# A change to a kernel

A Trainium2 kernel in raw Bass. Each change is traced through the code before it is run; then its result is given, and at the end why.

## The inputs

The reference program's inputs, by name, type and shape:

~~~text
x: float32 [4, 512, 256]
ctx_1024: float32 [4, 512, 256]
L0_ffn_rms_w: float32 [256]
L0_ffn_gate_w: float32 [8, 256]
L0_ffn_W1: float32 [8, 256, 1024]
L0_ffn_b1: float32 [8, 1024]
L0_ffn_W2: float32 [8, 1024, 256]
L0_ffn_b2: float32 [8, 256]
L1_xattn_Wq: float32 [256, 256]
L1_xattn_bq: float32 [256]
L1_xattn_Wk: float32 [256, 256]
L1_xattn_bk: float32 [256]
L1_xattn_Wv: float32 [256, 256]
L1_xattn_bv: float32 [256]
L1_xattn_Wo: float32 [256, 256]
L1_xattn_bo: float32 [256]
L1_ffn_gate_w: float32 [256, 8]
L1_ffn_w1: float32 [8, 256, 1024]
L1_ffn_w2: float32 [8, 1024, 256]
~~~

## The kernel

This version passes the check below. Parts that the changes do not touch are left out, as marked.

~~~python
from contextlib import ExitStack
import concourse.bass as bass
from concourse import mybir
ALU = mybir.AluOpType
ACT = mybir.ActivationFunctionType
AX = mybir.AxisListType
F32 = mybir.dt.float32
F32R = mybir.dt.float32r
BF16 = mybir.dt.bfloat16
I32 = mybir.dt.int32
U32 = mybir.dt.uint32
P = 128
B, T, D = 4, 512, 256
H, HD = 16, 16
E, F = 8, 1024
NT = B * T // P
TB = T // P
DC = D // P
FC = F // P
HG = 4
NG = H // HG
SLOTS = B * NG
STEPS = SLOTS * TB
VW = 32
PAIR = 2
# ... lines 26 to 29 left out
AHEAD = 8
SEL_TILES = B * T // P + E - 1
CAP = 2 * T // E
LN_EPS = 1e-5
RMS_EPS = 1e-6
# ... lines 35 to 38 left out
        self.eng, self.sem, self.n = eng, sem, 0
    def link(self, ins):
        self.n += 1
        ins.then_inc(self.sem, 1)
        self.eng.wait_ge(self.sem, self.n)
# ... lines 44 to 50 left out
def rsqrt(dve, chain, y, x, tmp, scale, eps):
    v, u = tmp
    chain.link(dve.tensor_scalar(v, x, scale, eps, ALU.mult, ALU.add))
    chain.link(dve.tensor_scalar(u.bitcast(I32), v.bitcast(I32), 1, None, ALU.logical_shift_right))
    chain.link(dve.tensor_scalar(y.bitcast(I32), u.bitcast(I32), -1.0, RSQRT_MAGIC, ALU.mult, ALU.add))
    for _ in range(3):
        chain.link(dve.tensor_tensor(u, y, y, ALU.mult))
        chain.link(dve.scalar_tensor_tensor(u, u, -0.5, v, ALU.mult, ALU.mult))
# ... lines 59 to 64 stand in the diff
    if layer == 1:
        n_pieces["q"] = 2
# ... lines 67 to 96 left out
    steps = range(-AHEAD, STEPS + 12)
    index = {}
    for job in first + [job for t in steps for pos in range(2) for job, n in pieces.get((t, pos), []) if n == 0]:
        index[job] = len(index)
# ... lines 101 to 103 left out
def ring_schedule():
    place, owner = {}, []
    for t in range(-AHEAD, STEPS):
        for half in range(2):
            for kind, n in (("s", 2 * t + half), ("m", 2 * (t + AHEAD) + half)):
# ... lines 109 to 114 stand in the diff
    place, owner = ring_schedule()
    norm_kind = "q" if layer == 0 else "qt"
# ... lines 117 to 120 left out
    with ExitStack() as ctx:
        def sb(name, shape, dt):
            return ctx.enter_context(nc.sbuf_tensor(f"a{layer}_{name}", shape, dt))
        def sem(name):
            return m.ctx.enter_context(nc.semaphore(f"a{layer}_{name}"))
# ... lines 126 to 131 left out
        xn = sb("xn", [P, 2, 2, D], F32)
# ... lines 133 to 137 left out
        stats = sb("stats", [P, NT, 6], F32)
        mv = sb("mv", [P, NT, 2], F32)
        rstd = sb("rstd", [P, NT], F32)
        neg_mean = sb("neg_mean", [P, NT], F32)
        tmp = [sb(f"tmp{i}", [P, NT], F32) for i in range(2)]
        if layer == 0:
            ctx_t = sb("ctx_t", [P, 2, DC, T], F32)
            kf = sb("kf", [P, DC, T], F32)
            kst = sb("kst", [P, 2, DC, T], F32R)
            ctx_v = sb("ctx_v", [P, 2, TB, D], F32)
# ... lines 148 to 153 left out
        else:
            wq, wv, wo, bqk, ctx_t = m.wq, m.wv, m.wo, m.bqk, m.ctx_t
            bo = sb("bo_all", [P, D], F32)
            exp_first = sb("exp_first", [P, 1], F32)
# ... lines 158 to 164 stand in the diff
            k_ready = sem("k_ready")
            k_first = sem("k_first")
# ... lines 167 to 178 left out
        stats_done = sem("stats_done")
        xn_ready = sem("xn_ready")
        misc_full = sem("misc_full")
        misc_free = sem("misc_free")
        mx_full = sem("mx_full")
        mx_read = sem("mx_read")
# ... lines 185 to 187 left out
        exp_done = sem("exp_done")
        v_ready = sem("v_ready")
        pv_done = sem("pv_done")
        out_copied = sem("out_copied")
        att_added = sem("att_added")
# ... lines 193 to 204 left out
        def unit(kind, n):
            r = 2 * (place[kind, n] % 3)
            return ring[:, r:r + 2]
# ... lines 208 to 256 left out
        with nc.Block() as block:
            @block.sync
            def _(sp):
# ... lines 260 to 333 left out
                if layer == 0:
                    sp.wait_ge(k_ready, 1)
                    store_keys(sp, 0)
                sp.wait_ge(q_ready, 2)
                for i in range(2):
# ... lines 339 to 344 stand in the diff
                            load_ctx(b)
# ... lines 346 to 348 left out
                    for b in range(1, B):
# ... lines 350 to 355 stand in the diff
                pool.memset(vaug[:, :, :, :, HD:HD + 1], 1.0)
# ... lines 357 to 371 left out
                def keys(b):
                    rotated_keys(pool, chain, b)
                    if b:
                        pool.wait_ge(k_ready, b + 1)
                        store_keys(pool, b)
# ... lines 377 to 417 left out
            def _(pe):
# ... lines 419 to 459 left out
                def keep_awake(n):
                    for _ in range(n):
                        pe.matmul((misc if layer else m.ps_out)[:, 0:P], m.ident[:], m.ident[:], start=True, stop=True)
# ... lines 463 to 468 left out
                def job_a(job, jj):
                    _, b, half = job
# ... lines 471 to 478 left out
                def piece(job, n):
                    if n == 0 and index[job] and not (layer == 1 and job in first):
                        pe.wait_ge(misc_free, index[job])
# ... lines 482 to 484 left out
                def take_unit(kind, n):
# ... lines 486 to 492 stand in the diff
                        return
# ... lines 494 to 505 left out
                    to = take_unit("m", n)
# ... lines 507 to 510 left out
                def scores(n):
# ... lines 512 to 518 left out
                    to = take_unit("s", n)
# ... lines 520 to 523 left out
                def weigh(t, half):
# ... lines 525 to 528 left out
                    cols = slice(half * T // 2, (half + 1) * T // 2)
                    if half == 0:
                        pe.wait_ge(exp_done, 2 * t + 2)
                        if kc == 0:
                            pe.wait_ge(v_ready, b + 1 if layer == 0 else 2 * (b + 1))
# ... lines 534 to 537 left out
                    for h in range(HG):
                        ins = pe.matmul(m.ps_out[VW * h:VW * (h + 1), cols], vaug[:, b % NV, kc, HG * g + h], probs[:, t % 3, h, cols],
# ... lines 540 to 545 stand in the diff
                    for n in range(4):
# ... lines 547 to 550 left out
                if layer == 1:
# ... lines 552 to 555 left out
                    pe.wait_ge(misc_free, len(first))
                    pe.wait_ge(v_ready, 2 * B)
                    pe.wait_ge(bo_ready, 1)
                if layer == 0:
                    keep_awake(30)
                for t in steps:
# ... lines 562 to 567 stand in the diff
            @block.scalar
            def _(act):
                def act_job(job):
                    if job[0] in ("o", "a"):
                        return
                    act.wait_ge(misc_full, index[job] + 1)
                    if job[0] == "m":
# ... lines 575 to 577 left out
                        nc.scalar.copy(max_t[:, s % 2], misc[0:2 * MAX_ROWS]).then_inc(misc_free, 1)
                    elif job[0] == "qt":
                        nc.scalar.copy(xnt[:, job[1] % 2], bank(job)[:].rearrange("p (c t) -> p c t", c=DC)).then_inc(misc_free, 1)
# ... lines 581 to 626 left out
                for t in steps:
# ... lines 628 to 631 left out
                    for half in range(2):
                        n = 2 * t + half
                        if 0 <= t < STEPS:
# ... lines 635 to 637 left out
                            nc.scalar.activation(probs[:, t % 3, 2 * half:2 * half + 2], unit("s", n), ACT.Exp, scale=HD ** -0.5).then_inc(exp_done, 1)
                        if half == 1 and t >= TB and t % TB == 0 and t // TB <= SLOTS:
                            s = t // TB - 1
                            if s >= 2:
                                act.wait_ge(misc_full, index["o", s - 2] + 1)
                            act.wait_ge(pv_done, TB * (s + 1))
                            nc.scalar.copy(out_sb[:, s % 2], m.ps_out[:]).then_inc(out_copied, 1)
                        for job in ended.get((t, half), []):
                            act_job(job)
            @block.vector
# ... lines 648 to 654 stand in the diff
                    chain.link(ins)
                def tile_stats(b0, b1):
                    tiles = range(TB * b0, TB * b1)
                    cols = slice(TB * b0, TB * b1)
                    for i in tiles:
                        if layer == 0:
                            dve.wait_ge(x_in[i // TB], 16)
# ... lines 662 to 712 left out
                else:
                    added(1)
                    tile_stats(1, 2)
                    for i in range(2):
                        dve.wait_ge(misc_free, index["q", i] + 1)
# ... lines 718 to 723 left out
                    dve.tensor_tensor(bo[:], m.ps_out[:, 0:D], m.bo[:], ALU.add).then_inc(bo_ready, 1)
                tile_stats(1 if layer == 0 else 2, B)
                for t in steps:
                    for half in range(2):
# ... lines 728 to 733 stand in the diff
    def kept(name, shape, dt):
        return m.between.enter_context(nc.sbuf_tensor(f"a1_{name}", shape, dt))
    m.ctx_t = kept("ctx_t", [P, B, DC, T], F32)
# ... lines 737 to 740 left out
    with ExitStack() as ctx:
        def sb(name, shape, dt):
            return ctx.enter_context(nc.sbuf_tensor(f"e0_{name}", shape, dt))
# ... lines 744 to 753 stand in the diff
        before = sb("before", [P, E, E], F32)
        tile_no = sb("tile_no", [P, SEL_TILES], F32)
        upper_b = sb("upper_b", [P, P], BF16)
        ones_b = sb("ones_b", [P, P], BF16)
        lane_no = sb("lane_no", [P, P], F32)
        place = sb("place", [P, 1 + SEL_TILES], F32)
# ... lines 760 to 768 stand in the diff
        score = m.score
# ... lines 770 to 777 left out
        which = sb("which", [P, SEL_TILES, E], F32)
# ... lines 779 to 787 left out
        high = sb("high", [P, SEL_TILES], F32)
# ... lines 789 to 796 left out
        ys = sb("ys", [P, 2, D], F32)
        wk = sb("wk", [P, DC, D], F32)
        minus = sb("minus", [P, P], F32R)
# ... lines 800 to 811 stand in the diff
        ranks_full = sem("ranks_full")
# ... lines 813 to 827 left out
        wk_in = sem("wk_in")
# ... lines 829 to 833 left out
        k_rest = sem("k_rest")
# ... lines 835 to 846 stand in the diff
            @block.sync
# ... lines 848 to 856 stand in the diff
                def turn_of_loop(i, ks=range(2)):
# ... lines 858 to 870 left out
            def _(pool):
                def gather(n):
                    if n >= n_tiles:
                        return
# ... lines 875 to 881 stand in the diff
                for n in range(n_tiles):
# ... lines 883 to 886 left out
            def _(act):
                def load_ctx(b):
                    act.dma_start(m.ctx_t[:, b], dram["ctx_t"][b].rearrange("p (c t) -> p c t", c=DC)).then_inc(ctx_in[b], 16)
                def high(u):
                    act.wait_ge(k_full, u + 1)
                    nc.scalar.activation(kst[:, u // DC, 0, u % DC], key_bank(u), ACT.Identity, bias=m.bqk[:, 1, u % DC:u % DC + 1]).then_inc(k_high, 1)
                def low(u):
                    act.wait_ge(k_rest, u + 1)
                    nc.scalar.activation(kst[:, u // DC, 1, u % DC], key_bank(u), ACT.Identity, bias=m.bqk[:, 1, u % DC:u % DC + 1]).then_inc(k_low, 1)
                load_ctx(0)
                act.dma_start(wk[:], dram["wk"]).then_inc(wk_in, 16)
                act.dma_start(m.bqk[:], dram["bqk"]).then_inc(wk_in, 16)
                nc.scalar.activation(minus[:], m.ident[:], ACT.Identity, scale=-1.0)
                for b in range(1, B):
# ... lines 901 to 920 stand in the diff
                high(4)
                for u in range(5, N_KEYS):
                    high(u)
# ... lines 924 to 928 left out
                def turn_of_loop(it, ks=range(2)):
                    for k in ks:
# ... lines 931 to 933 left out
                        for half in range(2):
                            act.wait_ge(h_full, 2 * n + half + 1)
                            for q in range(4):
                                fc = 4 * half + q
                                nc.scalar.activation(hid[:, k, fc], m.ps_st[:, 2 * k + half, q * P:(q + 1) * P], ACT.Silu,
                                                     bias=wts[:, k, w1_cols + FC * D + fc:w1_cols + FC * D + fc + 1]).then_inc(hid_ready, 1)
# ... lines 940 to 942 left out
            def _(pe):
                def keep_awake(n):
                    for _ in range(n):
                        pe.matmul(m.ps_st[:, 3, 0:P], m.ident[:], m.ident[:], start=True, stop=True)
                def keys(u):
# ... lines 948 to 955 stand in the diff
                def keys_rest(u):
# ... lines 957 to 992 stand in the diff
                              onehot_b[:, i:i + 1].to_broadcast([P, NT - 1 - i, E]), start=(i == 0), stop=False, skip_group_check=True)
                pe.matmul(m.ps_misc[:, 0:NT * E], upper_b[:], flat, start=False, stop=True, skip_group_check=True)
# ... lines 995 to 1006 stand in the diff
                def turn(k):
# ... lines 1008 to 1015 stand in the diff
                ins.then_inc(xst_full, 1)
                def turn_of_loop(it, ks=range(2)):
                    for k in ks:
# ... lines 1019 to 1021 left out
                        for half in range(2):
                            wait_from(pe, hid_ready, 8 * n - 12 + 4 * half)
# ... lines 1024 to 1041 left out
                keep_awake(16)
            @block.vector
# ... lines 1044 to 1069 stand in the diff
                chain.link(dve.tensor_reduce(score[:], prob[:], AX.X, ALU.add))
                chain.link(dve.reciprocal(score[:], score[:]))
                chain.link(dve.tensor_tensor(prob[:], prob[:], score[:].unsqueeze(2).to_broadcast([P, NT, E]), ALU.mult))
# ... lines 1073 to 1106 left out
                chain.link(dve.tensor_scalar(high[:], table[:, 1], float(P), -1.0, ALU.mult, ALU.add))
                chain.link(dve.tensor_tensor(token[:], high[:], table[:, 0], ALU.add))
                dve.tensor_scalar(from_row[:], token[:], 0.0, None, ALU.max)
# ... lines 1110 to 1115 stand in the diff
                def turn_of_loop(it, ks=range(2)):
                    for k in ks:
                        n = it * 2 + k
                        if not isinstance(n, int) or n + 1 < n_tiles:
                            dve.wait_ge(xst_full, n + 2)
                            dve.tensor_tensor(xst[:, 1 - k], turned, weight.to_broadcast([P, DC, P]), ALU.mult).then_inc(xst_ready, 1)
                        dve.wait_ge(y_full, n + 1)
                        wait_from(dve, y_stored[k], 16 * it)
                        dve.tensor_tensor(ys[:, k], m.ps_max[:, k, 0:D], wts[:, k, W0_COLS - D:W0_COLS], ALU.add).then_inc(y_copied, 1)
                turns(dve, n_tiles // 2, turn_of_loop)
                turn_of_loop(n_tiles // 2, range(1))
def moe_top_k(nc, m, dram):
    with ExitStack() as ctx:
        def sb(name, shape, dt):
            return ctx.enter_context(nc.sbuf_tensor(f"e1_{name}", shape, dt))
        def sem(name):
            return m.ctx.enter_context(nc.semaphore(f"e1_{name}"))
        x = m.x
        NE = B * E
        PICKS = 2 * NE
        PAIRS = NT // 2
# ... lines 1137 to 1144 stand in the diff
        stats = sb("stats", [P, NT, 6], F32)
# ... lines 1146 to 1151 stand in the diff
        prob_j = sb("prob_j", [P, 2, 2, B, E], F32)
        rows = sb("rows", [PICKS, 2, T // 2], F32)
# ... lines 1154 to 1167 left out
        ys = sb("ys", [P, 2, B, D], F32)
        half_b = sb("half_b", [P, 2, TB, D], BF16)
# ... lines 1170 to 1180 stand in the diff
        picks_turned = sem("picks_turned")
        routed = sem("routed")
# ... lines 1183 to 1206 left out
        with nc.Block() as block:
            @block.sync
            def _(sp):
# ... lines 1210 to 1225 stand in the diff
                        load_weights(e, part)
                sp.wait_ge(y_added[0], 16 * B * (E // 2))
                sp.wait_ge(y_added[1], 16 * B * (E // 2 - 1))
                for b in range(B):
                    sp.wait_ge(last_added[b], 16)
                    sp.dma_start(xn[:, TB * b:TB * (b + 1)], dram["acc"][b * T:(b + 1) * T].rearrange("(j p) d -> p j d", p=P)).then_inc(sum_in[b], 16)
# ... lines 1232 to 1236 left out
            def _(pool):
                pool.memset(zero[:], 0.0).then_inc(zero_set, 1)
                for part in range(2):
                    pool.wait_ge(w_hi[part], 1)
                    cols = slice(part * HALF, (part + 1) * HALF)
                    pool.tensor_tensor(wr[:, 0, 1, cols], wf[:, cols], wr[:, 0, 0, cols].bitcast(F32), ALU.subtract).then_inc(w_lo_first, 1)
                def gather(e):
                    for b in range(B):
                        pool.indirect_dma_start(xg[:, e % 2, b], None, dram["xl"], bass.IndirectOffsetOnAxis(token[:, e, b:b + 1], 0)).then_inc(gathered[e % 2], 16)
                def scatter(e):
                    if e:
                        pool.wait_ge(y_added[1 - e % 2], 16 * B * ((e + 1) // 2))
                    for b in range(B):
                        pool.wait_ge(y_copied, B * e + b + 1)
                        done = y_added[e % 2] if e < E - 1 else last_added[b]
# ... lines 1252 to 1258 stand in the diff
                for e in range(E):
# ... lines 1260 to 1266 left out
            def _(act):
                def weights_high(e):
                    for part in range(2):
# ... lines 1270 to 1280 stand in the diff
                for e in range(E):
                    for fc in range(FC):
# ... lines 1283 to 1286 left out
                        nc.scalar.activation(hf[:, fc % 4], m.ps_st[:, fc % 4], ACT.Gelu_apprx_tanh).then_inc(h_copied, 1)
# ... lines 1288 to 1290 left out
            def _(pe):
# ... lines 1292 to 1316 stand in the diff
                    ins = pe.transpose(m.ps_misc[0:PICKS, j * P:(j + 1) * P], prob_j[:, j].rearrange("p h b e -> p (h b e)"), m.ident[:])
                ins.then_inc(picks_turned, 1)
                keep_awake(100)
                pe.wait_ge(picks_ready, 2)
                pe.transpose(m.ps_out[:, 0:PICKS], best[:], m.ident[0:PICKS, 0:PICKS])
                pe.transpose(m.ps_out[:, PICKS:2 * PICKS], best_tok[:], m.ident[0:PICKS, 0:PICKS]).then_inc(picks_turned, 1)
# ... lines 1323 to 1338 left out
                for e in range(E):
# ... lines 1340 to 1353 left out
                    for b in range(B):
                        if B * e + b >= 2:
                            pe.wait_ge(y_copied, B * e + b - 1)
                        for fc in range(FC):
                            if b == 0:
                                pe.wait_ge(h_split, FC * e + fc + 1)
                            for hp, wp in terms:
                                ins = pe.matmul(y_bank[b % 2][:, 0:D], hr[:, hp, fc, b * P:(b + 1) * P], wr[:, k, wp, HALF + fc * D:HALF + (fc + 1) * D],
                                                start=(fc == 0 and (hp, wp) == (0, 0)), stop=(fc == FC - 1 and (hp, wp) == (0, 1)))
                        ins.then_inc(y_full, 1)
# ... lines 1364 to 1382 stand in the diff
                for h in range(2):
                    ins = dve.tensor_tensor(prob_j[:, :, h].rearrange("p j b e -> p b j e"), prob[:].rearrange("p (b h j) e -> p h b j e", b=B, h=2)[:, h],
# ... lines 1385 to 1388 left out
                for r in range(CAP // 8):
                    cols = slice(8 * r, 8 * r + 8)
                    chain.link(dve.max(best[:, cols], rows[:, r % 2]))
# ... lines 1392 to 1398 stand in the diff
                dve.wait_ge(picks_turned, 3)
# ... lines 1400 to 1407 left out
                def split_x(e):
                    dve.wait_ge(x_full, e + 1)
                    chain.link(dve.tensor_copy(xt[:, 0], m.ps_max[:]))
                    dve.tensor_tensor(xt[:, 1], m.ps_max[:], xt[:, 0].bitcast(F32), ALU.subtract).then_inc(x_split, 1)
                def weights_low(e, part, q):
                    if q == 0:
                        dve.wait_ge(w_hi[part], e + 1)
                    cols = slice(part * HALF + q * QUARTER, part * HALF + (q + 1) * QUARTER)
# ... lines 1416 to 1447 left out
def setup(nc, ctx, dram):
# ... lines 1449 to 1454 stand in the diff
    m.ps_ring = ctx.enter_context(nc.psum_tensor("ps_ring", [P, 6, 512], F32))
    m.ps_max = m.ps_ring[:, 0:2]
    m.ps_st = m.ps_ring[:, 2:6]
    m.ps_out = ctx.enter_context(nc.psum_tensor("ps_out", [P, 512], F32))
    m.ps_misc = ctx.enter_context(nc.psum_tensor("ps_misc", [P, 512], F32))
    m.ident_in = ctx.enter_context(nc.semaphore("ident_in"))
    for name, shape in (("q_scr", (B, 3, D, T)), ("k_scr", (B, 3, D, T)),
                        ("ys", (B * T + SEL_TILES * P, D)), ("xl", (B * T, D)), ("acc", (B * T, D))):
        dram[name] = nc.dram_tensor(f"scratch_{name}", shape, F32).ap()
# ... lines 1464 to 1481 left out
    bias = (scaled[:, None] * np.arange(T, dtype=f)[None]).reshape(NG, PAIR, 2, T).transpose(2, 0, 1, 3).astype(f)
# ... lines 1483 to 1500 left out
        "tile_no": full(np.arange(SEL_TILES, dtype=f)),
# ... lines 1502 to 1506 left out
    ctx = np.asarray(i["ctx_1024"])
    turned = np.arange(D).reshape(H // 2, 2, HD).transpose(2, 1, 0).reshape(D)
    ctx_t = ctx.transpose(0, 2, 1)[:, turned].reshape(B, DC, P, T).transpose(0, 2, 1, 3).reshape(B, P, DC * T)
# ... lines 1510 to 1515 left out
    b1 = np.asarray(i["L0_ffn_b1"]).reshape(E, FC, P).transpose(0, 2, 1)
# ... lines 1517 to 1535 left out
    arrays, dram = {}, {}
    for name, a in {**laid_out(np, inputs), **shape_constants(np)}.items():
        arrays[f"in_{name}"] = a
        dram[name] = nc.dram_tensor(f"in_{name}", a.shape, _mybir.dt.from_np(a.dtype), kind="ExternalInput").ap()
# ... lines 1540 to 1542 left out
~~~

## The check

Each version is built for the chip and then run in the instruction-level simulator with its race detector on. The run must end, and the outputs must be finite and agree with the reference within bounds. A version can fail by a data race, a semaphore race, a deadlock, NaN or inf, wrong values, a read of memory that it has not written, or a refusal by the build. The simulator fills memory that was never written with NaN and refuses most reads of bytes that still belong to an earlier tile. The race detector takes semaphore waits and drains, with what follows from them, as order. Queue order serves between TensorE's matmuls and transposes, except in the row-tile case below; on another engine it does not order a compute instruction's write after an earlier compute instruction's read, whatever the distance. It also counts as data races, when nothing orders them, two engines on one PSUM bank and 32-partition quadrant, reads included; two matmuls from different row tiles of one tiling mode into one bank and quadrant; and two Pool instructions in which different Q7 cores both read or both write the same 16 partitions, the cores being counted from each operand's start partition. A wait on an engine's compute instruction covers its earlier compute instructions. Most reads of SBUF or PSUM bytes last written under another tensor's name are refused, padding included.

## Change 1, to the kernel above

~~~diff
--- before.py
+++ after.py
@@ -59,6 +59,46 @@
         chain.link(dve.scalar_tensor_tensor(y, u, 1.5, y, ALU.add, ALU.mult))
 class Memory:
     pass
+NORM = ((1.0 + RMS_EPS, LN_EPS * RMS_EPS), (1.0, LN_EPS))
+def normalise(dve, chain, m, layer, b0, b1):
+    ln = m.ln
+    tiles, cols = range(TB * b0, TB * b1), slice(TB * b0, TB * b1)
+    for i in tiles:
+        ins = dve.bn_stats(ln.stats[:, i], m.x[:, i])
+    chain.link(ins)
+    for i in tiles:
+        ins = dve.bn_aggr(ln.mv[:, i], ln.stats[:, i])
+    chain.link(ins)
+    rsqrt(dve, chain, ln.rstd[:, cols], ln.mv[:, cols, 1], [z[:, cols] for z in ln.tmp], *NORM[layer])
+    for b in range(b0, b1):
+        for i in range(TB * b, TB * (b + 1)):
+            ins = dve.tensor_scalar(ln.xn[b][:, i % TB], m.x[:, i], ln.mv[:, i, 0:1], ln.rstd[:, i:i + 1], ALU.subtract, ALU.mult)
+        ins.then_inc(m.xl_ready, 1)
+def turn_normalised(pe, m, b, to):
+    pe.wait_ge(m.xl_ready, b + 1)
+    for c in range(DC):
+        for j in range(TB):
+            ins = pe.transpose(to[:, c, j * P:(j + 1) * P], m.ln.xn[b][:, j, c * P:(c + 1) * P], m.ident[:])
+    ins.then_inc(m.xt_full, 1)
+def keep_turned(dve, m, layer, b, of):
+    dve.wait_ge(m.xt_full, b + 1)
+    to = m.ln.xnt[b % 3]
+    if layer == 0:
+        dve.wait_ge(m.ln_consts_in, 32)
+        ins = dve.tensor_tensor(to, of, m.rms_t[:].unsqueeze(2).to_broadcast([P, DC, T]), ALU.mult)
+    else:
+        ins = dve.tensor_copy(to, of)
+    ins.then_inc(m.xt_copied, 1)
+def gate_products(pe, m, b, to):
+    pe.wait_ge(m.xt_copied, b + 1)
+    for j in range(TB):
+        for c in range(DC):
+            ins = pe.matmul(to[:, j * E:(j + 1) * E], m.ln.xnt[b % 3][:, c, j * P:(j + 1) * P], m.gate[:, c], start=(c == 0), stop=(c == DC - 1))
+    ins.then_inc(m.logits_full, 1)
+def store_normalised(eng, m, dram, b):
+    eng.wait_ge(m.xl_ready, b + 1)
+    eng.dma_start(dram["xl"][T * b:T * (b + 1)].rearrange("(j p) d -> p j d", p=P), m.ln.xn[b][:]).then_inc(m.xl_stored, 16)
+EARLY_AT = {(60, 1): ("x", 0), (61, 1): ("x", 1), (62, 1): ("x", 2), (63, 1): ("l", 0)}
 def attention_schedule(layer):
     pieces, ended = {}, {}
     n_pieces = {"a": 2}
@@ -109,6 +149,9 @@
                 if 0 <= n < 2 * STEPS:
                     place[kind, n] = len(owner)
                     owner.append((kind, n))
+            if (t, half) in EARLY_AT:
+                place[EARLY_AT[t, half]] = len(owner)
+                owner.append(EARLY_AT[t, half])
     return place, owner
 def attention(nc, m, layer, dram):
     first, pieces, ended, steps, index, q_at = attention_schedule(layer)
@@ -158,7 +201,24 @@
             xnt = sb("xnt", [P, 2, DC, 2 * P], F32)
             att = sb("att", [P, TB, D], F32)
             att_t = sb("att_t", [P, DC, T], F32)
-        x_in = [sem(f"x_in{b}") for b in range(B)]
+        ln = m.ln = Memory()
+        ln.stats, ln.mv, ln.rstd, ln.tmp = stats, mv, rstd, tmp
+        ln.xnt = [sb(f"ln_xnt{b}", [P, DC, T], F32)[:] for b in range(3 - layer)]
+        if layer == 0:
+            ln.xn = [ctx_t[:, b].rearrange("p c t -> p (c t)").rearrange("p (j d) -> p j d", d=D) for b in range(2)] + [ctx_v[:, 0]]
+        else:
+            ln.xn = [ctx_t[:, b].rearrange("p c t -> p (c t)").rearrange("p (j d) -> p j d", d=D) for b in range(3)]
+            ln.xnt.append(ctx_t[:, 3])
+        m.xl_ready = sem("xl_ready")
+        m.xt_full = sem("xt_full")
+        m.xt_copied = sem("xt_copied")
+        m.logits_full = sem("logits_full")
+        m.xl_stored = sem("xl_stored")
+        if layer == 0:
+            m.logits_in = sem("logits_in")
+            m.ln_consts_in = sem("ln_consts_in")
+            m.x_in = [sem(f"x_in{b}") for b in range(B)]
+        x_in = m.x_in
         if layer == 0:
             consts_in = sem("consts_in")
             ctx_in = [sem(f"ctx_in{i}") for i in range(2)]
@@ -339,6 +399,9 @@
                     store_queries(sp, i)
                 for part in range(3):
                     load(0, part)
+                if layer == 0:
+                    sp.dma_start(m.rms_t[:], dram["rms_t"]).then_inc(m.ln_consts_in, 16)
+                sp.dma_start(m.gate[:], dram[f"gate{layer}"]).then_inc(m.ln_consts_in, 16)
                 for t in steps:
                     for b in range(1, B):
                         if layer == 0 and b >= 2 and t == 16 * b - 38:
@@ -350,6 +413,8 @@
                         for part in range(2):
                             if t == 16 * b - 15 + 4 * part:
                                 load(b, part)
+                for b in range(3):
+                    store_normalised(sp, m, dram, b)
             @block.gpsimd
             def _(pool):
                 chain = Counter(pool, pool_chain)
@@ -486,7 +551,10 @@
                     at = place[kind, n]
                     if at >= 3:
                         was, k = owner[at - 3]
-                        pe.wait_ge(mx_read if was == "m" else exp_done, k + 1)
+                        if was == "l":
+                            pe.wait_ge(m.logits_in, layer + 1)
+                        else:
+                            pe.wait_ge({"m": mx_read, "s": exp_done, "x": m.xt_copied}[was], k + 1)
                     return unit(kind, n)
                 def maxima_scores(n):
                     if not 0 <= n < 2 * STEPS:
@@ -540,6 +608,17 @@
                                         start=(kc == 0 and half == 0), stop=(kc == TB - 1 and half == 1), skip_group_check=True)
                     if half == 1:
                         ins.then_inc(pv_done, 1)
+                def early(t, half):
+                    if (t, half) not in EARLY_AT:
+                        return
+                    kind, n = EARLY_AT[t, half]
+                    to = take_unit(kind, n)
+                    if kind == "x":
+                        turn_normalised(pe, m, n, to)
+                    else:
+                        pe.wait_ge(m.ln_consts_in, 32 + 16 * layer)
+                        for b in range(3):
+                            gate_products(pe, m, b, to[:, 0, TB * E * b:TB * E * (b + 1)])
                 pe.wait_ge(m.ident_in, 16)
                 if layer == 1:
                     pe.wait_ge(m.a1_consts_in, 80)
@@ -562,6 +641,7 @@
                     for half in range(2):
                         scores(2 * t + half)
                         maxima_scores(2 * (t + AHEAD) + half)
+                        early(t, half)
                         weigh(t - 1, half)
                         for job, n in pieces.get((t, half), []):
                             piece(job, n)
@@ -648,7 +728,7 @@
             def _(dve):
                 chain = Counter(dve, dve_chain)
                 def added(b):
-                    dve.wait_ge(x_in[b], 16)
+                    dve.wait_ge(x_in[b], 32)
                     y = probs[:].rearrange("p a h t -> p (a h t)")
                     for i in range(TB * b, TB * (b + 1)):
                         ins = dve.scalar_tensor_tensor(x[:, i], y[:, D * i:D * (i + 1)], m.score[:, i:i + 1], x[:, i], ALU.mult, ALU.add)
@@ -728,6 +808,21 @@
                         maxima(2 * (t + AHEAD) + half)
                         for job in ended.get((t, half), []):
                             dve_job(job)
+                        if (t, half) == (56 + layer, 1):
+                            if layer == 0:
+                                dve.wait_ge(att_added, 3 * NG)
+                                dve.wait_ge(k_ready, B)
+                                dve.wait_ge(v_ready, B)
+                            else:
+                                dve.wait_ge(misc_free, index["a", 2, 1] + 1)
+                            normalise(dve, chain, m, layer, 0, 3)
+                        if (t, half) in EARLY_AT:
+                            kind, n = EARLY_AT[t, half]
+                            if kind == "x":
+                                keep_turned(dve, m, layer, n, unit(kind, n))
+                            else:
+                                dve.wait_ge(m.logits_full, 3)
+                                dve.tensor_copy(m.logits[:, 0:3 * TB], unit(kind, n)[:, 0, 0:3 * TB * E].rearrange("p (n e) -> p n e", e=E)).then_inc(m.logits_in, 1)
     if layer == 1:
         m.between.close()
 def moe_top1(nc, m, dram):
@@ -744,10 +839,10 @@
         def sem(name):
             return m.ctx.enter_context(nc.semaphore(f"e0_{name}"))
         x = m.x
-        xn = sb("xn", [P, NT, D], F32)
-        xnt = sb("xnt", [P, 4, DC, 2, P], F32)
-        rms_t = sb("rms_t", [P, DC], F32)
-        gate = sb("gate", [P, DC, E], F32)
+        ln = m.ln = Memory()
+        ln.xn = {3: sb("xn", [P, TB, D], F32)[:]}
+        ln.xnt = [sb("xnt", [P, DC, T], F32)[:]]
+        rms_t = m.rms_t
         upper = sb("upper", [P, P], F32)
         tie = sb("tie", [P, E], F32)
         steps = sb("steps", [P, NT], F32)
@@ -760,9 +855,9 @@
         stats = sb("stats", [P, NT, 6], F32)
         mv = sb("mv", [P, NT, 2], F32)
         rstd = sb("rstd", [P, NT], F32)
-        neg_mean = sb("neg_mean", [P, NT], F32)
         tmp = [sb(f"tmp{i}", [P, NT], F32) for i in range(2)]
-        logits = sb("logits", [P, NT, E], F32)
+        ln.stats, ln.mv, ln.rstd, ln.tmp = stats, mv, rstd, tmp
+        logits = m.logits
         prob = sb("prob", [P, NT, E], F32)
         work = sb("work", [P, NT, E], F32)
         top = sb("top", [P, NT], F32)
@@ -800,12 +895,6 @@
         kst = sb("kst", [P, B, 2, DC, T], F32R)
         silu_first = sb("silu_first", [P, 1], F32)
         consts_in = sem("consts_in")
-        xl_stored = sem("xl_stored")
-        stats_done = sem("stats_done")
-        xl_ready = sem("xl_ready")
-        xt_full = sem("xt_full")
-        xt_copied = sem("xt_copied")
-        logits_full = sem("logits_full")
         max_off = sem("max_off")
         exp_done = sem("exp_done")
         onehot_ready = sem("onehot_ready")
@@ -835,12 +924,12 @@
         k_low = sem("k_low")
         N_KEYS = B * DC
         def key_bank(u):
-            return m.ps_max[:, u] if u < 2 else m.ps_st[:, (u - 2) % 3]
+            return m.ps_st[:, 2 + u] if u < 2 else m.ps_st[:, (u - 2) % 4]
         def store_keys(eng, b):
             eng.wait_ge(k_low, DC * (b + 1))
             for r, part in enumerate((0, 0, 1)):
                 eng.dma_start(dram["k_scr"][b, r].rearrange("(c p) t -> p c t", p=P), kst[:, b, part].bitcast(F32)).then_inc(m.k_stored, 16)
-        consts = ((rms_t, "rms_t"), (gate, "gate0"), (upper, "upper"), (tie, "tie"), (steps, "steps"), (before, "before"), (tile_no, "tile_no"), (lane_no, "lane_no"), (place, "place"))
+        consts = ((upper, "upper"), (tie, "tie"), (steps, "steps"), (before, "before"), (tile_no, "tile_no"), (lane_no, "lane_no"), (place, "place"))
         w1_cols = DC * F
         n_tiles = SEL_TILES
         with nc.Block() as block:
@@ -848,9 +937,7 @@
             def _(sp):
                 for dst, src in consts:
                     sp.dma_start(dst[:], dram[src]).then_inc(consts_in, 16)
-                for b in range(B):
-                    sp.wait_ge(xl_ready, TB * (b + 1))
-                    sp.dma_start(dram["xl"][T * b:T * (b + 1)].rearrange("(j p) d -> p j d", p=P), xn[:, TB * b:TB * (b + 1)]).then_inc(xl_stored, 16)
+                store_normalised(sp, m, dram, 3)
                 for b in range(2):
                     store_keys(sp, b)
                 sp.wait_ge(routed, 1)
@@ -875,7 +962,7 @@
                     if n >= 2:
                         pool.wait_ge(xst_full, n - 1)
                     pool.indirect_dma_start(xs[:, n % 2], None, dram["xl"], bass.IndirectOffsetOnAxis(from_row[:, n:n + 1], 0)).then_inc(xs_in[n % 2], 16)
-                pool.wait_ge(xl_stored, 16 * B)
+                pool.wait_ge(m.xl_stored, 16 * B)
                 pool.wait_ge(table_ready, 1)
                 gather(0)
                 gather(1)
@@ -901,20 +988,14 @@
                     load_ctx(b)
                 for dst, src in ((m.wv, "wv"), (m.wq, "wq"), (m.bv_t, "bv_t"), (m.wo, "wo"), (m.bo, "bo")):
                     act.dma_start(dst[:], dram[src]).then_inc(m.a1_consts_in, 16)
-                for i in range(NT):
-                    if i == 0:
-                        act.wait_ge(stats_done, 1)
-                    nc.scalar.activation(xn[:, i], x[:, i], ACT.Identity, bias=neg_mean[:, i:i + 1], scale=rstd[:, i:i + 1]).then_inc(xl_ready, 1)
-                    if i == 3:
-                        act.wait_ge(wk_in, 32)
-                        high(0)
-                    if i == 5:
-                        high(1)
+                act.wait_ge(wk_in, 32)
+                act.wait_ge(max_off, 1)
+                nc.scalar.activation(prob[:], work[:], ACT.Exp).then_inc(exp_done, 1)
+                high(0)
+                high(1)
                 low(0)
                 low(1)
                 high(2)
-                act.wait_ge(max_off, 1)
-                nc.scalar.activation(prob[:], work[:], ACT.Exp).then_inc(exp_done, 1)
                 high(3)
                 low(2)
                 low(3)
@@ -948,8 +1029,10 @@
                     b, o = u // DC, u % DC
                     if o == 0:
                         pe.wait_ge(ctx_in[b], 16)
-                    if u >= 5:
-                        pe.wait_ge(k_low, u - 2)
+                    if u < 2:
+                        pe.wait_ge(m.xt_copied, B)
+                    if u >= 4:
+                        pe.wait_ge(k_low, u - 3)
                     for c in range(DC):
                         ins = pe.matmul(key_bank(u), wk[:, c, o * P:(o + 1) * P], m.ctx_t[:, b, c], start=(c == 0), stop=False, skip_group_check=True)
                     ins.then_inc(k_full, 1)
@@ -957,36 +1040,12 @@
                     pe.wait_ge(k_high, u + 1)
                     pe.matmul(key_bank(u), minus[:], kst[:, u // DC, 0, u % DC], start=False, stop=True, skip_group_check=True).then_inc(k_rest, 1)
                 keep_awake(20)
+                turn_normalised(pe, m, 3, m.ps_st[:, 0:2])
+                gate_products(pe, m, 3, m.ps_out[:, 3 * TB * E:NT * E])
                 pe.wait_ge(wk_in, 32)
                 keys(0)
                 keys(1)
-                for r in range(NT // 2 + 2):
-                    if r < NT // 2:
-                        pe.wait_ge(xl_ready, 2 * r + 2)
-                        if r >= 4:
-                            pe.wait_ge(xt_copied, r - 3)
-                        for c in range(DC):
-                            for j in range(2):
-                                ins = pe.transpose(m.ps_st[:, r % 4, (2 * c + j) * P:(2 * c + j + 1) * P], xn[:, 2 * r + j, c * P:(c + 1) * P], m.ident[:])
-                        ins.then_inc(xt_full, 1)
-                    if r < 2:
-                        continue
-                    if r == 2:
-                        pe.wait_ge(consts_in, 16 * len(consts))
-                    pe.wait_ge(xt_copied, r - 1)
-                    for j in range(2):
-                        i = 2 * (r - 2) + j
-                        for c in range(DC):
-                            ins = pe.matmul(m.ps_out[:, i * E:(i + 1) * E], xnt[:, (r - 2) % 4, c, j], gate[:, c], start=(c == 0), stop=(c == DC - 1))
-                    ins.then_inc(logits_full, 1)
-                keys_rest(0)
-                keys_rest(1)
-                pe.wait_ge(xt_copied, NT // 2)
-                keys(2)
-                keys(3)
-                keys_rest(2)
                 pe.wait_ge(onehot_ready, 1)
-                pe.wait_ge(k_low, 2)
                 flat = onehot_b[:].rearrange("p n e -> p (n e)")
                 for i in range(NT - 1):
                     pe.matmul(m.ps_misc[:, (i + 1) * E:NT * E].rearrange("p (n e) -> p n e", e=E), ones_b[:],
@@ -995,12 +1054,17 @@
                 for i in range(NT):
                     ins = pe.matmul(m.ps_max[:, 0, 0:E], ones_b[:], onehot_b[:, i], start=(i == 0), stop=(i == NT - 1))
                 ins.then_inc(ranks_full, 1)
+                keys_rest(0)
+                keys_rest(1)
+                keys(2)
+                keys(3)
+                keys_rest(2)
+                keys(4)
                 keys_rest(3)
-                keys(4)
-                for u in range(5, N_KEYS):
-                    keys(u)
-                    keys_rest(u - 1)
+                keys(5)
+                keys_rest(4)
                 pe.wait_ge(places_ready, 1)
+                pe.wait_ge(k_low, 2)
                 for i in range(NT):
                     ins = pe.matmul(m.ps_max[:, 1, 0:2 * SEL_TILES], in_lane[:, i], numbers_b[:, i].rearrange("p a n -> p (a n)"), start=(i == 0), stop=(i == NT - 1))
                 ins.then_inc(table_full, 1)
@@ -1008,8 +1072,12 @@
                     for c in range(DC):
                         ins = pe.transpose(m.ps_misc[:, c * P:(c + 1) * P], xs[:, k, c * P:(c + 1) * P], m.ident[:])
                     return ins
+                for u in range(6, N_KEYS):
+                    keys(u)
+                    keys_rest(u - 1)
                 keys_rest(N_KEYS - 1)
-                keep_awake(28)
+                pe.wait_ge(k_low, 6)
+                keep_awake(8)
                 pe.wait_ge(k_low, N_KEYS)
                 pe.wait_ge(xs_in[0], 16)
                 ins = turn(0)
@@ -1044,26 +1112,12 @@
             def _(dve):
                 chain = Counter(dve, dve_chain)
                 dve.memset(ones_b[:], 1.0)
-                for i in range(NT):
-                    ins = dve.bn_stats(stats[:, i], x[:, i])
-                chain.link(ins)
-                for i in range(NT):
-                    ins = dve.bn_aggr(mv[:, i], stats[:, i])
-                chain.link(ins)
-                rsqrt(dve, chain, rstd[:], mv[:, :, 1], [z[:] for z in tmp], 1.0 + RMS_EPS, LN_EPS * RMS_EPS)
-                dve.scalar_tensor_tensor(neg_mean[:], mv[:, :, 0], -1.0, rstd[:], ALU.mult, ALU.mult).then_inc(stats_done, 1)
+                normalise(dve, chain, m, 0, 3, 4)
+                keep_turned(dve, m, 0, 3, m.ps_st[:, 0:2])
                 dve.wait_ge(consts_in, 16 * len(consts))
                 dve.tensor_copy(upper_b[:], upper[:])
-                weight = rms_t[:].unsqueeze(2)
-                for r in range(NT // 2):
-                    dve.wait_ge(xt_full, r + 1)
-                    if r >= 4:
-                        dve.wait_ge(logits_full, r - 3)
-                    dve.tensor_tensor(xnt[:, r % 4].rearrange("p c j t -> p c (j t)"), m.ps_st[:, r % 4].rearrange("p (c t) -> p c t", c=DC),
-                                      weight.to_broadcast([P, DC, 2 * P]), ALU.mult).then_inc(xt_copied, 1)
-                dve.wait_ge(logits_full, NT // 2)
-                lg = m.ps_out[:, 0:NT * E].rearrange("p (n e) -> p n e", e=E)
-                chain.link(dve.tensor_copy(logits[:], lg))
+                dve.wait_ge(m.logits_full, B)
+                chain.link(dve.tensor_copy(logits[:, 3 * TB:], m.ps_out[:, 3 * TB * E:NT * E].rearrange("p (n e) -> p n e", e=E)))
                 chain.link(dve.tensor_reduce(top[:], logits[:], AX.X, ALU.max))
                 dve.tensor_tensor(work[:], logits[:], top[:].unsqueeze(2).to_broadcast([P, NT, E]), ALU.subtract).then_inc(max_off, 1)
                 dve.wait_ge(exp_done, 1)
@@ -1110,6 +1164,7 @@
                 chain.link(dve.tensor_tensor(empty[:], empty[:], place[:, 1:], ALU.mult))
                 chain.link(dve.tensor_tensor(to_row[:], token[:], empty[:], ALU.add))
                 dve.engine_nop().then_inc(table_ready, 1)
+                weight = rms_t[:].unsqueeze(2)
                 dve.wait_ge(xst_full, 1)
                 turned = m.ps_misc[:, 0:D].rearrange("p (c t) -> p c t", c=DC)
                 dve.tensor_tensor(xst[:, 0], turned, weight.to_broadcast([P, DC, P]), ALU.mult).then_inc(xst_ready, 1)
@@ -1137,8 +1192,9 @@
         HALF = DC * F
         QUARTER = HALF // 2
         xn = sb("xn", [P, NT, D], F32)
-        xnt = sb("xnt", [P, 4, 2, DC, P], F32)
-        gate = sb("gate", [P, DC, E], F32)
+        ln = m.ln = Memory()
+        ln.xn = {3: sb("xn3", [P, TB, D], F32)[:]}
+        ln.xnt = [sb("xnt", [P, DC, T], F32)[:]]
         row_base = sb("row_base", [PICKS, 1], F32)
         turned = sb("turned", [P, P], F32)
         zero = sb("zero", [P, D], F32)
@@ -1146,6 +1202,7 @@
         mv = sb("mv", [P, NT, 2], F32)
         rstd = sb("rstd", [P, NT], F32)
         tmp = [sb(f"tmp{i}", [P, NT], F32) for i in range(2)]
+        ln.stats, ln.mv, ln.rstd, ln.tmp = stats, mv, rstd, tmp
         work = sb("work", [P, NT, E], F32)
         prob = sb("prob", [P, NT, E], F32)
         top = sb("top", [P, NT], F32)
@@ -1170,11 +1227,6 @@
         consts_in = sem("consts_in")
         zero_set = sem("zero_set")
         zeroed = sem("zeroed")
-        xn_ready = sem("xn_ready")
-        xn_stored = sem("xn_stored")
-        xt_full = sem("xt_full")
-        xt_copied = sem("xt_copied")
-        logits_full = sem("logits_full")
         max_off = sem("max_off")
         exp_done = sem("exp_done")
         picks_ready = sem("picks_ready")
@@ -1210,16 +1262,13 @@
                 def load_weights(e, part):
                     cols = slice(part * HALF, (part + 1) * HALF)
                     sp.dma_start(wf[:, cols], dram["w1"][e, :, cols]).then_inc(w_in[part], 16)
-                sp.dma_start(gate[:], dram["gate1"]).then_inc(consts_in, 16)
                 sp.dma_start(row_base[:], dram["row_base"]).then_inc(consts_in, 16)
                 sp.dma_start(turned[:], dram["turned"]).then_inc(consts_in, 16)
                 for part in range(2):
                     load_weights(0, part)
                 sp.wait_ge(zero_set, 1)
                 sp.dma_start(dram["acc"].rearrange("(n p) d -> p n d", p=P), zero[:].unsqueeze(1).to_broadcast([P, NT, D])).then_inc(zeroed, 16)
-                for b in range(B):
-                    sp.wait_ge(xn_ready, TB * (b + 1))
-                    sp.dma_start(dram["xl"][b * T:(b + 1) * T].rearrange("(n p) d -> p n d", p=P), xn[:, TB * b:TB * (b + 1)]).then_inc(xn_stored, 16)
+                store_normalised(sp, m, dram, 3)
                 for e in range(1, E):
                     for part in range(2):
                         weight_low_ready(sp, part, e - 1)
@@ -1252,7 +1301,7 @@
                         pool.indirect_dma_start(dram["acc"], bass.IndirectOffsetOnAxis(token[:, e, b:b + 1], 0), ys[:, e % 2, b], None,
                                                 compute_op=ALU.add).then_inc(done, 16)
                 pool.wait_ge(routed, 1)
-                pool.wait_ge(xn_stored, 16 * B)
+                pool.wait_ge(m.xl_stored, 16 * B)
                 pool.wait_ge(zeroed, 16)
                 gather(0)
                 gather(1)
@@ -1270,11 +1319,6 @@
                         act.wait_ge(w_in[part], 16 * (e + 1))
                         cols = slice(part * HALF, (part + 1) * HALF)
                         nc.scalar.copy(wr[:, e % 2, 0, cols], wf[:, cols]).then_inc(w_hi[part], 1)
-                for r in range(PAIRS):
-                    act.wait_ge(xt_full, r + 1)
-                    if r >= 4:
-                        act.wait_ge(logits_full, r - 3)
-                    nc.scalar.copy(xnt[:, r % 4], m.ps_st[:, r % 4].rearrange("p (j c t) -> p j c t", j=2, c=DC)).then_inc(xt_copied, 1)
                 act.wait_ge(max_off, 1)
                 nc.scalar.activation(prob[:], work[:], ACT.Exp).then_inc(exp_done, 1)
                 weights_high(0)
@@ -1292,25 +1336,10 @@
                 def keep_awake(n):
                     for _ in range(n):
                         pe.matmul(m.ps_st[:, 3, 0:P], m.ident[:], m.ident[:], start=True, stop=True)
-                keep_awake(38)
-                for r in range(PAIRS + 1):
-                    if r < PAIRS:
-                        pe.wait_ge(xn_ready, 2 * r + 2)
-                        if r >= 4:
-                            pe.wait_ge(xt_copied, r - 3)
-                        for j in range(2):
-                            for c in range(DC):
-                                ins = pe.transpose(m.ps_st[:, r % 4, (DC * j + c) * P:(DC * j + c + 1) * P], xn[:, 2 * r + j, c * P:(c + 1) * P], m.ident[:])
-                        ins.then_inc(xt_full, 1)
-                    if r == 0:
-                        pe.wait_ge(consts_in, 48)
-                        continue
-                    pe.wait_ge(xt_copied, r)
-                    for j in range(2):
-                        i = 2 * (r - 1) + j
-                        for c in range(DC):
-                            ins = pe.matmul(m.ps_out[:, i * E:(i + 1) * E], xnt[:, (r - 1) % 4, j, c], gate[:, c], start=(c == 0), stop=(c == DC - 1))
-                    ins.then_inc(logits_full, 1)
+                keep_awake(24)
+                turn_normalised(pe, m, 3, m.ps_st[:, 0:2])
+                gate_products(pe, m, 3, m.ps_out[:, 3 * TB * E:NT * E])
+                pe.wait_ge(consts_in, 32)
                 keep_awake(14)
                 pe.wait_ge(picks_ready, 1)
                 for j in range(2):
@@ -1364,19 +1393,13 @@
             @block.vector
             def _(dve):
                 chain = Counter(dve, dve_chain)
-                for i in range(NT):
-                    ins = dve.bn_stats(stats[:, i], x[:, i])
-                chain.link(ins)
-                for i in range(NT):
-                    ins = dve.bn_aggr(mv[:, i], stats[:, i])
-                chain.link(ins)
-                rsqrt(dve, chain, rstd[:], mv[:, :, 1], [z[:] for z in tmp], 1.0, LN_EPS)
-                for i in range(NT):
-                    dve.tensor_scalar(xn[:, i], x[:, i], mv[:, i, 0:1], rstd[:, i:i + 1], ALU.subtract, ALU.mult).then_inc(xn_ready, 1)
-                dve.wait_ge(logits_full, PAIRS)
-                lg = m.ps_out[:, 0:NT * E].rearrange("p (n e) -> p n e", e=E)
-                chain.link(dve.tensor_reduce(top[:], lg, AX.X, ALU.max))
-                dve.tensor_tensor(work[:], lg, top[:].unsqueeze(2).to_broadcast([P, NT, E]), ALU.subtract).then_inc(max_off, 1)
+                normalise(dve, chain, m, 1, 3, 4)
+                keep_turned(dve, m, 1, 3, m.ps_st[:, 0:2])
+                dve.wait_ge(m.logits_full, B)
+                lg = m.logits
+                chain.link(dve.tensor_copy(lg[:, 3 * TB:], m.ps_out[:, 3 * TB * E:NT * E].rearrange("p (n e) -> p n e", e=E)))
+                chain.link(dve.tensor_reduce(top[:], lg[:], AX.X, ALU.max))
+                dve.tensor_tensor(work[:], lg[:], top[:].unsqueeze(2).to_broadcast([P, NT, E]), ALU.subtract).then_inc(max_off, 1)
                 dve.wait_ge(exp_done, 1)
                 chain.link(dve.tensor_reduce(top[:], prob[:], AX.X, ALU.add))
                 chain.link(dve.reciprocal(top[:], top[:]))
@@ -1392,7 +1415,7 @@
                     chain.link(dve.max_index(best_at[:, cols], best[:, cols], rows[:, r % 2]))
                     if r < CAP // 8 - 1:
                         chain.link(dve.match_replace(rows[:, (r + 1) % 2], best[:, cols], rows[:, r % 2], -1.0))
-                dve.wait_ge(consts_in, 48)
+                dve.wait_ge(consts_in, 32)
                 dve.tensor_scalar(best_tok[:], best_at[:], row_base[:], None, ALU.add).then_inc(picks_ready, 1)
                 dve.wait_ge(picks_turned, 2)
                 dve.tensor_copy(picks[:], m.ps_out[:, 0:2 * PICKS].rearrange("p (w h n) -> p w h n", w=2, h=2)).then_inc(picks_ready, 1)
@@ -1449,6 +1472,9 @@
     m = Memory()
     m.ctx = ctx
     m.between = ctx.enter_context(ExitStack())
+    m.logits = ctx.enter_context(nc.sbuf_tensor("logits", [P, NT, E], F32))
+    m.rms_t = ctx.enter_context(nc.sbuf_tensor("rms_t", [P, DC], F32))
+    m.gate = ctx.enter_context(nc.sbuf_tensor("gate", [P, DC, E], F32))
     m.x = ctx.enter_context(nc.sbuf_tensor("x_res", [P, NT, D], F32))
     m.ident = ctx.enter_context(nc.sbuf_tensor("ident", [P, P], F32))
     m.score = ctx.enter_context(nc.sbuf_tensor("score", [P, NT], F32))
~~~

### Trace

1. The diff, in order.
- New helpers `normalise`, `turn_normalised`, `keep_turned`, `gate_products`, `store_normalised`, and `EARLY_AT`.
- Ring: three "x" owners and one "l" owner appended.
- Attention: `ln.xnt` buffers, `ln.xn` laid over `ctx_t`/`ctx_v`, five semaphores per layer, and shared `x_in`, `logits_in`, `ln_consts_in`.
- SP: loads of `rms_t` and `gate`, and three stores to `xl`.
- PE: `take_unit` and `early`. DVE: `added` waits 32, `normalise` at (56+layer, 1), and copies at the `EARLY_AT` steps.
- `moe_top1`: only batch 3 is normalised, key banks move, and the ACT and PE orders change.
- `moe_top_k`: the same for batch 3, `consts_in` drops to 32, and `xn3` is new.
- `setup`: `logits`, `rms_t`, `gate` become resident.

2. Ring places. STEPS is 16*4 = 64. "m" entries stop at t = 55, so 128 + 112 = 240 owners come before t = 56. Then s112..s121 take 240..249, x0 250, s122 251, s123 252, x1 253, s124 254, s125 255, x2 256, s126 257, s127 258, l0 259. The x and l entries all fall in unit 1 (ring banks 2, 3). The s entries between them use units 0 and 2.

3. Is a unit overwritten before it is read? x0 waits on owner 247 = s119, `exp_done` >= 120. x1 waits `xt_copied` >= 1, x2 waits >= 2, l0 waits >= 3. s122 looks back to s120, and s124 to s122. PE calls `scores`, then `maxima_scores`, then `early`, which is the order of `place`. No entry looks back at "l", so that branch is never taken. DVE reads unit 1 only after `xt_full` or `logits_full`, so no two engines share one of these banks.

4. Does DVE overwrite live bytes in `ctx_t`/`ctx_v`? Layer 0 waits `att_added` 12, `k_ready` 4 and `v_ready` 4, which follow the key and value work of every batch. In layer 1 PE passed `pe.wait_ge(v_ready, 2 * B)` before its steps, and DVE waits `misc_free` for job ("a", 2, 1), which PE produced later. `ln.xnt[2]` in layer 1 is `ctx_t[:, 3]`, under the same order. The tensor names stay the same, so no read crosses a name.

5. Could the wait at (56+layer, 1) block DVE's own later work? Batch 2's slots end with step 47; ACT copies slot 11 at (48, 1). `dve_job` for that step runs before the wait. The piece placement is left out, so the exact end of ("a", 2, 1) cannot be checked; nine steps are available. For layer 0 the incrementer of `att_added` is also left out.

6. Reuse of `stats`, `mv`, `rstd`, `tmp`. `normalise` rewrites tiles 0..11. Earlier DVE reads are covered by `chain.link`. Consumers of the old `rstd` for batches 0..2 precede their queries, hence the waited attention results. Batch 3's columns are untouched.

7. Counts. `xl_ready` rises once per batch: 3 in attention, 4 in the MoE block. `xt_full`, `xt_copied` and `logits_full` do the same. `gate_products` writes columns 32b..32b+31 of one bank, 96 in all. Each start/stop pair finishes before the next start, so clearing bits over the bank, as the Trainium skill's PSUM page describes, harms no open sum. Batch 3 goes to `ps_out[:, 96:128]` and `logits[:, 12:]`. `ln_consts_in` is 32 after layer 0's two loads and 48 with `gate1`; PE waits 32 and 48. `x_in` collects 16 per layer, so `added` needs 32.

8. `moe_top1` key banks in `ps_st`: u = 0, 1 use 2, 3; u = 2..7 use 0, 1, 2, 3, 0, 1. Key 4 waits `k_low` 1, key 5 waits 2, key 6 waits 3, key 7 waits 4: each is exactly the prior user. Key 2's bank 0 held batch 3's transpose, released by `xt_copied` 4 at key 0. `keep_awake(8)` writes bank 3 after `k_low` 6, when key 5's last read is done.

9. Is there a cycle between ACT and PE? ACT runs exp, high 0, 1, low 0, 1, high 2, 3, low 2, 3, high 4, and then the loop from 5. PE issues keys 0, 1 before `onehot_ready`; exp needs only `max_off`, which needs `logits_full` 4, issued earlier. Then rest 0, 1, keys 2, 3, rest 2, keys 4, rest 3, keys 5, rest 4. rest 4 needs high 4, after low 3, which needs rest 3, already issued. rest 5 needs high 5, after high 4. The low calls after key 4 are left out; taking low(u-1) after high(u), keys 6 and 7 close too.

10. `moe_top_k`. `consts_in` receives two loads, 32, and both printed waits say 32. PE's `gate1` wait was passed in attention. `xn` is filled later from `acc`. `keep_awake(24)` uses bank 3 of `ps_st`, the transpose banks 0 and 1. `ps_out[:, 0:64]` is rewritten only after `picks_ready`, after DVE's logits copy.

11. DRAM `xl`. The gathers wait `m.xl_stored` 64, all four stores. Layer 1's stores follow layer 0's gathers, whose data PE consumed in an earlier block.

12. Do the three attention stores still read their source when the next block reuses the bytes? SP does not wait for `xl_stored`; only Pool does, in the MoE block. The DMA page of the Trainium skill says that only the full completion count shows a transfer done. For layer 1 the source is `ctx_t[:, 0:3]`, the first 12 KiB of the `between` area; `e1_xn`, 16 KiB, is the first `e1` tensor. `xn` is written only after `y_added`, which follows Pool's `xl_stored` wait. That closes if tensors are placed as a stack.

13. For layer 0 the sources sit behind attention tensors whose declarations are left out. Early writers in `moe_top1` (ACT into `kst`, DMA into `wk`) are not behind `xl_stored`. Neither the overlap nor what the block's end orders is printed, so this stays open. In the base code the `kst` stores to `k_scr` likewise have no printed wait inside the MoE block; that does not settle it.

14. Space. Layer 0 attention grows by 12 KiB and layer 1 by 8 KiB, plus under 1 KiB resident; the total cannot be formed. Semaphores: 12 added, 4 saved by sharing `x_in`, 11 removed in the MoE blocks.

15. Every printed count, bank and order closes. The riskiest new access is the in-flight store from `ctx_t`/`ctx_v` across the block boundary. For layer 1 `pool.wait_ge(m.xl_stored, 16 * B)` ahead of `y_added` closes it; for layer 0 it rests on lines not printed. The forecast is a pass, with a data race there as the main alternative.

Verdict before the run: it passes the check (chance of passing: 61 in 100).

### Result

The version passed the check. It also gave the right result on a Trainium2 chip.

## Why change 1 passed

A near version failed with a data race:

~~~text
RaceCondition: Single-core race (core 0)
READ(x_res) without proper synchronization with prior op WRITE(x_res) which is DVE instruction #729, but this READ is only synchronized with DVE instructions through #728.
Prior Instruction I-7662 : DVE TensorTensor wait:S[a1_misc_full]>=56 out=[dt.float32@x_res_set+2560:[[4096, 128], [1, 512]]] in=[dt.float32@ps_misc_set:[[512, 128], [1, 512]], dt.float32@x_res_set+2560:[[4096, 128], [1, 512]]] op=AluOpType.add  update:S[a1_misc_free]++1
Current Instruction I-7673 : DVE BNStats out=[dt.float32@a1_stats_set+60:[[96, 128], [1, 6]]] in=[dt.float32@x_res_set+2560:[[4096, 128], [1, 256]]] 
~~~

From that version to this one:

~~~diff
--- before.py
+++ after.py
@@ -814,4 +814,6 @@
                                 dve.wait_ge(k_ready, B)
                                 dve.wait_ge(v_ready, B)
+                            else:
+                                dve.wait_ge(misc_free, index["a", 2, 1] + 1)
                             normalise(dve, chain, m, layer, 0, 3)
                         if (t, half) in EARLY_AT:
~~~

The easiest place to break is DVE's read of `x` in `normalise(dve, chain, m, layer, 0, 3)` at `(56 + layer, 1)`. In layer 1 the last writer of tiles 10 and 11 is DVE's own attention add for job `("a", 2, 1)`, and nothing else printed makes DVE wait for that add.

The near version lacks only `dve.wait_ge(misc_free, index["a", 2, 1] + 1)`. Its message pairs I-7662, the TensorTensor add into `x_res_set+2560` with 512 elements (10 * 256, so tiles 10 and 11), with I-7673, the BNStats of tile 10. The add waits `a1_misc_full` >= 56, so its index is 55, and it increments `a1_misc_free`. The wait for 56 therefore covers DVE #729, where the near version was ordered only through #728. Layer 0 has its own line, `dve.wait_ge(att_added, 3 * NG)`; who increments that semaphore is not printed.

The deciding rule: a read after a write on one Vector queue needs a wait or an explicit drain, and the Trainium skill's VectorE page says that the DRAIN after every DVE op does not make it safe. That page also says one intervening DVE op removed the stale read in its measurements. Here the ids leave ten, so harm on a chip from the near version is unclear and not run.

The trace in hindsight. The pass was foreseen, but the decisive pair was not. Steps 4 and 5 meet the `misc_free` wait, as cover for `ctx_t` and as a possible block; no step asks who last wrote `x` before `bn_stats`.

Step 9, "exp needs only `max_off`": ACT also passes `act.wait_ge(wk_in, 32)` first. Step 10, "`ps_out[:, 0:64]` is rewritten": with `PICKS` = 64 the two transposes rewrite columns 0 to 127, logits columns 96 to 127 included; the order given still holds.

Steps 5, 6, 9 and 13 leaned on left-out lines. The pass settles for the simulator that no wait hangs, that the layer 0 stores raise no race, and that the space and semaphores of step 14 fit. The chip run gave the right result.

To carry over. When work on a resident buffer moves right behind its last writer on the same Vector queue, find that writer for each tile and check that a DVE wait or an explicit drain covers the writer; a wait on a later DVE compute instruction covers it too.
